# A change to a kernel

A Trainium2 kernel in raw Bass. Each change is traced through the code before it is run; then its result is given, and at the end why.

## The inputs

From the reference program:

~~~python
kernel_name = 'mk_conv_seq_d2_conv_nchw64_r4_22c021'
~~~

The reference program's inputs, by name, type and shape:

~~~text
x: float32 [8, 16, 64, 64]
L0_conv_ln_w: float32 [16]
L0_conv_ln_b: float32 [16]
L0_conv_dw_w: float32 [16, 1, 3, 3]
L0_conv_dw_b: float32 [16]
L0_conv_eca_w1: float32 [1, 1, 3]
L0_conv_eca_w2: float32 [1, 1, 3]
L0_conv_eca_w3: float32 [1, 1, 3]
L0_conv_eca_wc: float32 [1, 3, 3]
L0_conv_wq: float32 [16, 16]
L0_conv_wk: float32 [16, 16]
L0_conv_wv: float32 [16, 16]
L0_conv_down_w: float32 [8, 1, 2, 2]
L0_conv_down_b: float32 [8]
L0_conv_sa_w: float32 [1, 16]
L0_conv_sa_b: float32 [1]
L0_conv_po_w: float32 [16, 16]
L0_conv_po_b: float32 [16]
L1_conv_w_off: float32 [27, 16, 3, 3]
L1_conv_b_off: float32 [27]
L1_conv_w: float32 [16, 16, 3, 3]
L1_conv_b: float32 [16]
L1_conv_gamma: float32 [16]
L1_conv_beta: float32 [16]
~~~

## The kernel

This version passes the check below. Parts that the changes do not touch are left out, as marked.

~~~python
from contextlib import ExitStack
import numpy as np
import concourse.bass as bass
from concourse import mybir
F32 = mybir.dt.float32
BF16 = mybir.dt.bfloat16
ALU = mybir.AluOpType
ACT = mybir.ActivationFunctionType
AX = mybir.AxisListType
B, C, H, W = 8, 16, 64, 64
HW = H * W
P = B * C
WS = 8
NWR = H // WS
# ... lines 15 to 17 left out
HE = H + SHIFT
K1 = WS * WS
K2 = (WS // 2) ** 2
CH = 512
NCH = HW // CH
RPC = CH // W
KK = 9
OC = 3 * KK
PAIRS = B // 2
# ... lines 27 to 29 left out
NBLK = -(-H // NR)
# ... lines 31 to 34 left out
GR = 2
STEPS, SPC = H // 2, RPC // 2
THIRD = KK // 3 * NR
BASES = H + 2
SB, NB = 11, 6
SW = SB * NB
STARTS = (0, 6, 17, 28, 39, 43)
NG, GX = 3, 21
# ... lines 43 to 46 left out
XROWS = H + 2 * PADR + 1
WRING, MIRROR = 9, MS - 1
AHEAD = 6
ARING = 7
AIN = 5
NEG_V = 5
# ... lines 53 to 55 left out
GROUP = 16
XPARTS = ((0, 1), (1, 2), (2, 4), (4, NCH))
XS = (H + 2) * (W + 2)
_WCOLS = [("wq", C), ("wk", C), ("wv", C), ("po", C), ("sa", 1), ("woff", KK * OC), ("w", KK * C),
# ... lines 60 to 62 left out
_CCOLS = [("bmask", B), ("bmod", PAIRS), ("kxadd", 1), ("wide", 7 * B), ("ident", P), ("eps_bn", 1), ("h0", B), ("h1", B), ("ec", C), ("spread", 4 * P), ("eps_ln", 1), ("bmt", P), ("osum", P),
          ("lim", 1), ("plus", 1), ("low", 1), ("high", 1), ("half", 2), ("negh", 2), ("xrow", SW), ("selx", PAIRS * P)]
_GCOLS = [("negx", 1), ("gxg", CH), ("gpick", PAIRS * OC), ("jabs", NBLK * NR), ("yabs", H * KK)]
# ... lines 66 to 76 left out
def constants():
# ... lines 78 to 96 left out
    place = np.concatenate([32 * g + np.arange(OC) for g in range(PAIRS)])
    ch = np.full(P, -1)
    ch[place] = np.arange(PAIRS * OC) % OC
    isx = (ch >= KK) & (ch < 2 * KK)
    put("kxadd", (isx * (ch % 3 - 1.0))[:, None].astype(np.float32))
    s = np.arange(CH) % W
    put_general("gxg", isx[:, None] * s[None].astype(np.float32))
    put_general("gpick", (p[:, None] == place[None]).astype(np.float32))
    put("lim", np.where(isx, XLIM, np.where((ch >= 0) & (ch < KK), float(BR), 1e9))[:, None].astype(np.float32))
    isy = (ch >= 0) & (ch < KK)
    put("low", np.where(isy, -1.0, 1e30)[:, None].astype(np.float32))
    put("high", np.where(isy, 2.0, 1e30)[:, None].astype(np.float32))
    put("plus", (BR - p // GROUP % MS * 1.0)[:, None])
# ... lines 110 to 116 left out
    used = (lane < NG * GX) * 1.0
# ... lines 118 to 126 left out
    y, k = np.meshgrid(np.arange(H), np.arange(KK), indexing="ij")
# ... lines 128 to 131 left out
def build(nc, x, wpack, rpack, boff, consts, gconsts, out):
    ctx = ExitStack()
    with ctx:
# ... lines 135 to 138 left out
        px_dram = nc.dram_tensor("px_scratch", (B, H, KK, W), F32, kind="Internal").ap()
        offd = nc.dram_tensor("offset_rows", (2, H, OC, PAIRS, SW), F32, kind="Internal").ap()
        splitd = nc.dram_tensor("split_rows", (4, 2, P, H + 4, W), BF16, kind="Internal").ap()
        vertd = nc.dram_tensor("vertical_rows", (2 * MS, H + 4, KK, PAIRS, SW), F32, kind="Internal").ap()
        x0t = sb("x0", [P, HW])
# ... lines 144 to 151 left out
        two = sb("two", [P, 2, 2 * CH])
        rs = two[:, 0, CH:CH + P * 2].rearrange("p (h a) -> p h a", h=2)
        small = sb("small", [P, 64])
        neg = sb("neg", [P, 2, CH], BF16)
        ecab = sb("ecab", [B, 128])
        flag = sb("flag", [1, 1], mybir.dt.int32)
        def cutter(name, n):
            region, at = sb(name, [P, n]), [0]
            def cut(k):
                if k is None:
                    at[0] = 0
                    return None
                at[0] += k
                assert at[0] <= n, (name, at[0], n)
                return region[:, at[0] - k:at[0]]
            return cut
        cut = cutter("region", 28204)
        xe = cut(HE * HE)
        qw = cut(HW)
        kw = cut(HW)
        vw = cut(HW)
        kv = cut(NWR * NWR * 2 * K2)
        x1 = cut(HW)
        ye = cut(HE * HE)
        cut(None)
        xs_late = cut(PAIRS // 2 * XS)
        cut(None)
        osam = cut(H * PAIRS * C)
        sxf = cut(KK * 2 * CH // 2)
        cut(8)
        px = sxf.rearrange("p (r a) -> p r a", r=PXR)
        aw = cut(H * KK * NR)
        img = cut(IR * KK * C)
        mk = cut(H * PAIRS * KK)
        cut(None)
        ring = cut(ARING * BASE).rearrange("p (r a) -> p r a", r=ARING)
        wd = cut(NB * PAIRS * (WRING + MIRROR) * C).rearrange("p (b r c) -> p b r c", b=NB * PAIRS, c=C)
        vert, logit = cut(BASE), cut(BASE)
        xst = cut(2 * NB * W).rearrange("p (u b x) -> p u b x", u=2, b=NB)
        xr = cut(4 * KK * SW // 2).bitcast(BF16).rearrange("p (u k s) -> p u k s", u=4, k=KK)
        selx = cut(PAIRS * P // 2).bitcast(BF16).rearrange("p (i m) -> p i m", i=PAIRS)
        cut2 = cutter("region2", PAIRS // 2 * XS + NGC)
# ... lines 194 to 201 left out
        on = cut2(2 * P).rearrange("p (u k) -> p u k", u=2)
        sm = cut2(2 * 3 * 2 * B).rearrange("p (u t k) -> p u t k", u=2, t=3)
        cut2(None)
        xs_soon = cut2(PAIRS // 2 * XS)
# ... lines 206 to 210 left out
        cut2(None)
        cut2(PAIRS // 2 * XS)
        wq = cut2(KK * 32).rearrange("p (v e o) -> p v e o", v=KK, e=2)
        cut2(None)
        cut2(PAIRS // 2 * XS)
        gc = cut2(NGC)
        band_rows = uu[:, 2].rearrange("p o a -> p (o a)").rearrange("p (k a) -> p k a", k=KK)
        def xs_of(g):
            return (xs_soon, xs_late)[g // 2][:, g % 2 * XS:(g % 2 + 1) * XS]
# ... lines 220 to 228 stand in the diff
            return wr[:, WCOL[name][0]:WCOL[name][1]]
        def r_(name):
            return rp[:, RCOL[name][0]:RCOL[name][1]]
        def c_(name, parts=P):
            return cst[0:parts, CCOL[name][0]:CCOL[name][1]]
        def grid(flat, c):
            return flat.rearrange("p (r c) -> p r c", c=c)
        def g_(name, parts=P):
            return gc[0:parts, GCOL[name][0]:GCOL[name][1]]
        ident = c_("ident")
# ... lines 239 to 276 left out
        conv_ready, raw_out, hi_out, res_out, mid_out, lo_out, enc_out, low_ready = [
            sem(n) for n in ("conv_ready", "raw_out", "hi_out", "res_out", "mid_out", "lo_out", "enc_out", "low_ready")]
        part_stored = [sem("part_stored%d" % h) for h in range(2)]
        sel_ready, wq_ready, pad_stored, over_ready = sem("sel_ready"), sem("wq_ready"), sem("pad_stored"), sem("over_ready")
        comp_in, vabs_ready, vsig_ready, vhat_ready, vm_ready, vert_stored = [
            sem(n) for n in ("comp_in", "vabs_ready", "vsig_ready", "vhat_ready", "vm_ready", "vert_stored")]
        xr_in, a_in = [sem("xr_in%d" % u) for u in range(4)], [sem("a_in%d" % u) for u in range(AIN)]
        xst_ready, wd_ready, wd_out = sem("xst_ready"), sem("wd_ready"), sem("wd_out")
        pxr_ready, abs_out, hat_ready, nhat_ready = sem("pxr_ready"), sem("abs_out"), sem("hat_ready"), sem("nhat_ready")
        tap_ready, prod_ready, cv_ready, zr_ready = sem("tap_ready"), sem("prod_ready"), sem("cv_ready"), sem("zr_ready")
# ... lines 287 to 319 left out
                if finish is not None:
                    finish()
                eng.nop()
        block = ctx.enter_context(nc.Block())
        LAST = 2
        XO = (PADR - 1) * (W + 2)
        def store_px(eng, n, u, h):
            for g in range(PAIRS):
                row = 32 * g + KK
# ... lines 329 to 335 stand in the diff
        def _(sp):
            flat_x = x.rearrange("b c h w -> (b c) (h w)")
            for j, (c, d) in enumerate(XPARTS):
                if j == len(XPARTS) - 1:
                    sp.dma_start(cst[:, CFIRST:], consts[:, CFIRST:]).then_inc(k_in, 16)
                sp.dma_start(x0[:, c * CH:d * CH], flat_x[:, c * CH:d * CH]).then_inc(x_in[j], 16)
            sp.wait_ge(pads_ready, 7)
            for par in range(2):
                sp.dma_start(offd[par].rearrange("y k p s -> (y k p s)").rearrange("(p f) -> p f", p=P), xp[:, 0:H * OC * PSW // P]).then_inc(pad_stored, 16)
            for y in (0, H + 2):
                sp.dma_start(vertf[:, y * BASE:(y + 2) * BASE], xp[0:2 * MS, 0:2 * BASE]).then_inc(pad_stored, 16)
                sp.dma_start(splitd[:, :, :, y:y + 2, :].rearrange("c h p y s -> p (c h) (y s)"), neg.rearrange("p h (a s) -> p (h a) s", s=2 * W)).then_inc(pad_stored, 16)
            edges = [0] + [16 * j + 1 for j in range(1, 4)] + [H + 2]
# ... lines 349 to 354 left out
            def load_splits(b):
                for q in range(3):
                    rows = splitd.rearrange("c h p y s -> (c h) p y s").rearrange("a (g k) y s -> (a g) k y s", k=32)
                    k = KK + 3 * (2 - q)
                    sp.dma_start(xr[0:32, b % 4, 3 * q:3 * q + 3, 0:W], rows[:, k:k + 3, b + q, :]).then_inc(xr_in[b % 4], 16)
            def load_weights(b):
                for q in range(3):
                    at = (b + q + 1) * BASE - 3 * PSW * (q + 1)
                    sp.dma_start(ring[:, slot_of(b), 3 * PSW * q:3 * PSW * (q + 1)],
                                 vertf[:, at:at + 3 * PSW].unsqueeze(1).to_broadcast([2 * MS, C, 3 * PSW])).then_inc(a_in[b % AIN], 16)
            def load_compact(t):
                for to, k in ((vert, 0), (logit, 2 * KK)):
                    for par in range(2):
                        rows = offd[par, GROUP * t:GROUP * (t + 1), k:k + KK].rearrange("y k p s -> y (k p s)")
                        sp.dma_start(to[W * par:W * (par + 1), :], rows.unsqueeze(0).to_broadcast([MS, GROUP, BASE])).then_inc(comp_in, 16)
            def store_vertical(t):
                sp.wait_ge(vm_ready, t + 1)
                sp.dma_start(vertf[:, (2 + GROUP * t) * BASE:(2 + GROUP * (t + 1)) * BASE].rearrange("l (y f) -> l y f", y=GROUP), vert).then_inc(vert_stored, 16)
            def store_parts(n, h):
                sp.wait_ge(enc_out, 2 * n + h + 1)
                sp.wait_ge(lo_out, 2 * n + h + 1)
# ... lines 376 to 384 stand in the diff
                    store_parts(n, h)
                if n == 2:
                    for h in range(2):
                        sp.wait_ge(part_stored[h], 96 * 2)
# ... lines 389 to 427 stand in the diff
                        sp.dma_start(xs_of(g)[32 * kx:32 * (kx + 1), 0:XS - kx], xp[32 * g:32 * (g + 1), XO + kx:XO + XS]).then_inc(gc_in, 16)
                sp.dma_start(gc, gconsts).then_inc(gc_in, 16)
                for n in range(NCH):
                    sp.wait_ge(om_out, done(n, 2))
                    store_px(sp, n, n % 2, 0)
                sp.wait_ge(om_ready, done(NCH - 1, 2))
                for u in range(2):
                    sp.wait_ge(px_stored[u], 16 * B * NCH // 2)
                for line in range(0, PXR, GR):
# ... lines 437 to 454 left out
        def _(pool):
# ... lines 456 to 461 left out
            pool.memset(neg[:, :, :], 0.0).then_inc(pads_ready, 1)
# ... lines 463 to 468 left out
            pool.tensor_copy(v1.rearrange("p u w (b c) -> p (u w) b c", b=B)[:, :, :, 0:1],
                             c_("bmask").unsqueeze(1).unsqueeze(3).to_broadcast([P, 4, B, 1])).then_inc(pads_ready, 1)
            pool.wait_ge(w_in, 32)
            for slot, name in ((WQ, "wq"), (WK, "wk"), (WV, "wv"), (PO, "po")):
                pool.tensor_tensor(bd[:, slot, :].rearrange("p (b c) -> p b c", b=B), mid(w_(name), B), end(c_("bmask"), C), ALU.mult).then_inc(wb_ready, 1)
            pool.tensor_tensor(bd[:, SA, :].rearrange("p (b c) -> p b c", b=B), end(c_("bmask"), C),
                               w_("sa").unsqueeze(1).to_broadcast([P, B, C]), ALU.mult).then_inc(wb_ready, 1)
# ... lines 476 to 480 left out
            pool.tensor_copy(xe3[:, H:HE, :], xe3[:, 0:SHIFT, :]).then_inc(ext_ready, 1)
# ... lines 482 to 484 left out
            pool.tensor_tensor(bcol[:, :], bcol[:, :], c_("kxadd"), ALU.add).then_inc(wb_ready, 1)
# ... lines 486 to 490 left out
            def four(i):
                for jj in range(4):
# ... lines 493 to 495 left out
                    pool.tensor_tensor(
                        kb[:, u].rearrange("p w (b k) -> p w b k", b=B),
                        kw[:, bass.ds(n * 2 * K1, 2 * K1)].rearrange("p (w k) -> p w k", w=2).unsqueeze(2).to_broadcast([P, 2, B, K1]),
                        mid(c_("h0"), 2).unsqueeze(3).to_broadcast([P, 2, B, K1]), ALU.mult).then_inc(staged, 1)
                    pool.wait_ge(down_step, 4 * NCH)
                    pool.tensor_tensor(
                        kvb[:, u].rearrange("p w t (b k) -> p (w t) b k", b=B),
                        kv[:, bass.ds(n * 4 * K2, 4 * K2)].rearrange("p (w k) -> p w k", w=4).unsqueeze(2).to_broadcast([P, 4, B, K2]),
                        mid(c_("h1"), 4).unsqueeze(3).to_broadcast([P, 4, B, K2]), ALU.mult).then_inc(staged, 1)
            with pool.Fori(0, NWR - 1) as i:
# ... lines 506 to 508 left out
                rows = x13[:, bass.ds(WS * i + WS, WS), 1:W]
                pool.tensor_tensor(rows, rows, tap1, ALU.add).then_inc(lead_ready, 1)
            four(NWR - 1)
            pool.wait_ge(ye_out, done(31))
            pool.tensor_copy(ye3[:, 0:SHIFT, SHIFT:HE], ye3[:, H:HE, SHIFT:HE]).then_inc(yext_ready, 1)
            pool.wait_ge(yext_ready, 1)
            pool.tensor_copy(ye3[:, 0:H, 0:SHIFT], ye3[:, 0:H, W:HE]).then_inc(yext_ready, 1)
            pool.sem_inc(gx_ready, 2)
            with pool.Fori(0, NCH // 2) as step:
                for u in range(2):
# ... lines 519 to 521 left out
                    pool.tensor_tensor(two[:, u, CH:], two[:, u, CH:], x1[:, bass.ds(n * CH, CH)], ALU.mult).then_inc(gx_ready, 1)
# ... lines 523 to 525 left out
            for u in range(4):
                pool.wait_ge(sel_ready, 4 + u)
                pool.tensor_copy(xr[32:34, u], mid(c_("xrow")[32:34], KK)).then_inc(sel_ready, 1)
            pool.wait_ge(sel_ready, 8)
            pool.tensor_copy(selx[0:34], c_("selx")[0:34].rearrange("p (i m) -> p i m", i=PAIRS)).then_inc(sel_ready, 1)
            pool.wait_ge(sel_ready, 9)
            for u in range(2):
                pool.memset(xst[:, u, :, NG * GX:W], 0.0).then_inc(sel_ready, 1)
            for q in range(KK):
                k = 3 * (2 - q // 3) + q % 3
                pool.tensor_tensor(wq[:, q], mid(w_("w")[:, C * k:C * (k + 1)], 2), end(c_("negh" if q < NEG_V else "half"), C), ALU.mult).then_inc(wq_ready, 1)
# ... lines 537 to 548 stand in the diff
                for blk in range(NB):
                    pool.tensor_copy(xst[:, row % 2, blk, 0:NG * GX].rearrange("p (g x) -> p g x", g=NG),
                                     xp3[:, row:row + 7:3, 1 + STARTS[blk]:1 + GX + STARTS[blk]]).then_inc(xst_ready, 1)
            def masked(t):
# ... lines 553 to 566 stand in the diff
                    two[:, u, :].rearrange("p (r h c) -> p r h c", h=2, c=W)[:, :, h, :],
                    xp3[:, bass.ds(RPC * yc + PADR, RPC), 1:1 + W],
                    c_("bmask")[:, bass.ds(g + h * PAIRS, 1)].unsqueeze(2).to_broadcast([P, RPC, W]),
                    ALU.mult).then_inc(is_ready, 1)
            def difference(g, yc, rows_of_band):
                rows = bass.ds(RPC * yc, RPC)
                pool.tensor_tensor(
                    aw4[:, rows],
                    py4[:, rows, bass.ds(g, 1), :].rearrange("p r g k -> p (r g) k").unsqueeze(3).to_broadcast([P, RPC, KK, NR]),
                    mid(rows_of_band, RPC).unsqueeze(2).to_broadcast([P, RPC, KK, NR]), ALU.subtract).then_inc(ad_ready, 1)
            def modulate(n, g, yc):
                rows = bass.ds(RPC * yc, RPC)
                pool.wait_ge(ar_ready, done(n))
                pool.sem_inc(pool_turn, 1)
                pool.tensor_tensor(
                    aw4[:, rows], aw4[:, rows],
                    mk4[:, rows, bass.ds(g, 1), :].rearrange("p r g k -> p (r g) k").unsqueeze(3).to_broadcast([P, RPC, KK, NR]),
                    ALU.mult).then_inc(aw_ready, 1)
            def folds():
                for b in range(BASES):
                    if b + AHEAD < BASES + MS - 1:
                        windows(b + AHEAD)
                    if b % GROUP == 10 and b // GROUP + 1 < H // GROUP:
                        masked(b // GROUP + 1)
            def general_start():
                pool.memset(img4[:, :, 0:TOP], 0.0).then_inc(zeros_ready, 1)
                pool.memset(img4[:, :, TOP + H:IR], 0.0).then_inc(zeros_ready, 1)
# ... lines 594 to 618 left out
        def _(dve):
# ... lines 620 to 625 left out
            v.tensor_scalar(bd[:, MEAN, :].rearrange("p (b c) -> p b c", b=B), end(c_("bmask"), C), 1.0 / C, None, ALU.mult).then_inc(mean_ready, 1)
            def deviations(n):
                rows = slice(n * RPC, (n + 1) * RPC)
                dve.wait_ge(mu_ready, n + 1)
                v.tensor_tensor(xe3[:, rows, 0:W], x03[:, rows, :], grid(PS[:, 0, :], W), ALU.subtract).then_inc(xc_ready, 1)
# ... lines 631 to 633 left out
            def normalise(n):
                rows = xe3[:, n * RPC:(n + 1) * RPC, 0:W].rearrange("p (c r) w -> p c r w", r=2)
                dve.wait_ge(rb_ready, n + 1)
                v.tensor_tensor(rows, rows, PS[:, 2:6, 0:P].rearrange("p c (r w) -> p c r w", r=2), ALU.mult).then_inc(xn_ready, 1)
            def halve(m):
                dve.wait_ge(v_out, done(2 * m + 1))
                dve.wait_ge(k_out, done(2 * m + 1))
                for tap in range(4):
                    for t, src in enumerate((kw, vw)):
                        o = kv4[:, 2 * NWR * m:2 * NWR * (m + 1), t, :].rearrange("p w (r s) -> p w r s", r=4)
                        s4 = src[:, 2 * m * CH:2 * (m + 1) * CH].rearrange("p (w r a s b) -> p a b w r s", r=4, a=2, s=4, b=2)[:, tap // 2, tap % 2]
                        if tap == 0:
                            ins = v.tensor_scalar(o, s4, w_("down")[:, 0:1], w_("down_b") if t == 0 else 0.0, ALU.mult, ALU.add)
                        else:
                            dve.wait_ge(down_step, 8 * m + 2 * tap - 1 + t)
                            ins = v.scalar_tensor_tensor(o, s4, w_("down")[:, tap:tap + 1], o, ALU.mult, ALU.add)
# ... lines 650 to 667 left out
            def scores(n, u):
# ... lines 669 to 675 left out
                v.tensor_tensor(ee[:, u, 0:B * K1].rearrange("p (b k) -> p b k", b=B), s0,
                                end(sm[:, u, 0, 0:B], K1), ALU.subtract).then_inc(sub_ready, 1)
                v.tensor_tensor(ee[:, u, B * K1:].rearrange("p (b k) -> p b k", b=B), s1,
                                end(sm[:, u, 0, B:2 * B], K2), ALU.subtract).then_inc(sub_ready, 1)
# ... lines 680 to 683 left out
            def normalise_heads(n, u):
                dve.wait_ge(rcp_ready, done(n))
                dve.wait_ge(ot_ready, free(n))
                for hd in range(2):
                    v.tensor_tensor(on[:, u, :].rearrange("p (b c) -> p b c", b=B)[:, :, CS * hd:CS * (hd + 1)],
                                    PS[:, 3, hd * P:(hd + 1) * P].rearrange("p (b c) -> p b c", b=B)[:, :, CS * hd:CS * (hd + 1)],
                                    end(sm[:, u, 2, B * hd:B * (hd + 1)], CS), ALU.mult).then_inc(on_ready, 1)
            taps = [(0, 0)] + [(dy, dx) for dy in (-1, 0, 1) for dx in (-1, 0, 1) if (dy, dx) != (0, 0)]
            def conv_taps(which, i):
                first, last = (isinstance(i, int) and i == e for e in (0, NWR - 1))
                before = 0 if first else (KK - 2) * i
                for t in which:
# ... lines 696 to 701 left out
                    if t == 0:
                        ins = v.tensor_scalar(dst, src, wcol, w_("dw_b"), ALU.mult, ALU.add)
                    else:
# ... lines 705 to 708 left out
                        ins = v.scalar_tensor_tensor(dst, src, wcol, dst, ALU.mult, ALU.add)
# ... lines 710 to 729 left out
            v.reduce_sum(small[:, 48 + NWR:49 + NWR], x1[:, (H - WS) * W:], axis=AX.X).then_inc(eca_step, 1)
# ... lines 731 to 734 left out
            v.tensor_scalar(small[:, 16:32], c_("ec"), small[:, 0:1], None, ALU.mult).then_inc(eca_step, 1)
            dve.wait_ge(eca_sum, 1)
            v.tensor_scalar(ecab[:, 4:20], PS[0:B, 6, 0:C], 1.0 / HW, None, ALU.mult).then_inc(eca_step, 1)
            dve.wait_ge(eca_step, 4)
            steps = 4
            for t in range(3):
                for j, d in enumerate((1, 2, 4)):
# ... lines 742 to 744 left out
                    if t == 0:
                        ins = v.tensor_scalar(zz, src, wc, None, ALU.mult)
                    else:
                        dve.wait_ge(eca_step, steps - 2)
                        ins = v.scalar_tensor_tensor(zz, src, wc, zz, ALU.mult, ALU.add)
                    ins.then_inc(eca_step, 1)
                    steps += 1
            for j in range(3):
                for t in range(3):
# ... lines 754 to 757 left out
                    if j == t == 0:
                        ins = v.tensor_scalar(acc, src, wc, None, ALU.mult)
                    else:
                        ins = v.scalar_tensor_tensor(acc, src, wc, acc, ALU.mult, ALU.add)
# ... lines 762 to 766 left out
            for kx in range(3):
                part, e = slice(32 * kx, 32 * (kx + 1)), 2 * (kx % 2)
                v.tensor_tensor(
                    woff[part].rearrange("p t (b k) -> p t b k", b=2)[:, :, :, 0:OC],
                    w_("woff")[part].rearrange("p (t x k) -> p t x k", t=3, k=OC)[:, :, kx, :].unsqueeze(2).to_broadcast([32, 3, 2, OC]),
                    mid(c_("bmod")[part, e:e + 2], 3).unsqueeze(3).to_broadcast([32, 3, 2, OC]), ALU.mult).then_inc(woff_ready, 1)
            dve.wait_ge(eca_back, 1)
            v.tensor_tensor(small[:, 32:48], PS[:, 6, 32:48], c_("ec"), ALU.mult).then_inc(eca_step, 1)
# ... lines 775 to 778 left out
            def attended(n, u):
                dve.wait_ge(y_used, free(n))
                v.tensor_scalar(grid(two[:, u, 0:CH], W), ye3[:, bass.ds(n * RPC, RPC), 0:W],
                                small[:, 1:2], w_("down_b"), ALU.mult, ALU.add).then_inc(yc_ready, 1)
            def residual(n):
                dve.wait_ge(po_ready, done(n))
                v.scalar_tensor_tensor(xp3[:, n * RPC + PADR:(n + 1) * RPC + PADR, 1:1 + W], grid(PS[:, 2 + n % 4, :], W), w_("po_b"),
                                       x03[:, n * RPC:(n + 1) * RPC, :], ALU.add, ALU.add).then_inc(xl_ready, 1)
            dve.wait_ge(pad_stored, 16 * 6)
            attended(0, 0)
            attended(1, 1)
            for n in range(NCH):
                if n + 2 < NCH:
                    attended(n + 2, n % 2)
                residual(n)
            def split(n, h):
                raw = two[:, n % 2, h * CH:(h + 1) * CH]
                dve.wait_ge(raw_out, 2 * n + h + 1)
# ... lines 797 to 807 stand in the diff
                v.tensor_scalar(rows, rows, 1.0, 1.0, ALU.min, ALU.subtract).then_inc(nhat_ready, 1)
            for n in range(NCH):
                for h in range(2):
                    split(n, h)
            dve.wait_ge(over_ready, 2 * NCH)
            v.reduce_max(small[:, 10:11], small[:, 16:16 + 2 * NCH], axis=AX.X).then_inc(over_ready, 1)
            dve.wait_ge(over_ready, 2 * NCH + 1)
            v.tensor_tensor(small[:, 12:13], small[:, 10:11], c_("lim"), ALU.subtract).then_inc(off_max, 1)
            dve.wait_ge(off_row, 1)
# ... lines 817 to 821 left out
            def products(n, line, u):
                for t in range(3):
                    dve.wait_ge(t_ready, 3 * n + t + 5)
                    v.tensor_tensor(
                        uu[:, 2 * u:2 * u + 2, :, THIRD * t:THIRD * (t + 1)], PS[:, 2 * t:2 * t + 2, 0:THIRD * C].rearrange("p h (a o) -> p h o a", o=C),
                        aw4[:, bass.ds(line, 2), 3 * t:3 * t + 3, :].rearrange("p h k j -> p h (k j)").unsqueeze(2).to_broadcast([P, 2, C, THIRD]),
                        ALU.mult).then_inc(u_ready, 1)
            def totals(line, g):
                return os4[:, bass.ds(line, 2), bass.ds(g, 1), :].rearrange("p y g o -> p y (g o)")
            def interpolate_bases():
                def product(b, k):
# ... lines 833 to 836 left out
                    v.tensor_tensor(part, taps, part, ALU.mult).then_inc(prod_ready, 1)
                def statistics(c):
                    dve.wait_ge(zr_ready, 4 * (c + 1))
                    v.bn_stats(bns[:, 6 * c:6 * (c + 1)], z[:, c * CH:(c + 1) * CH]).then_inc(stats_ready, 1)
                for b in range(BASES):
                    dve.wait_ge(a_in[b % AIN], 48 * (b // AIN + 1))
                    for k in range(3):
                        product(b, k)
                        if b + 1 < BASES:
# ... lines 846 to 849 left out
            def general_start():
                dve.wait_ge(gc_in, 16 * 7)
                for n in range(NCH):
# ... lines 853 to 856 left out
                    for h in range(2):
                        v.scalar_tensor_tensor(two[:, n % 2, h * CH:(h + 1) * CH], PS[:, 2 * h + n % 2, :],
                                               bcol[:, :], g_("gxg"), ALU.add, ALU.add).then_inc(om_out, 1)
# ... lines 860 to 862 left out
                v.tensor_tensor(py4, py4, g_("yabs").rearrange("p (r k) -> p r k", k=KK).unsqueeze(2).to_broadcast([P, H, PAIRS, KK]),
                                ALU.add).then_inc(abs_ready, 1)
            def interpolate(p, g, band):
                dve.wait_ge(aw_ready, p * NCH + NCH + LAST + 1)
                dve.sem_inc(dve_turn, 1)
                with dve.Fori(0, STEPS) as step:
# ... lines 869 to 873 left out
                    v.tensor_reduce(part, uu[:, 0:2], AX.X, ALU.add).then_inc(part_ready, 1)
                    dve.wait_ge(part_ready, n + 1)
                    v.tensor_tensor(totals(2 * step, g), totals(2 * step, g), part, ALU.add).then_inc(os_ready, 1)
            def general_end():
                dve.wait_ge(os_ready, done(NBLK * PAIRS * STEPS - 1))
                dve.sem_inc(ob_ready, 1)
                with dve.Fori(0, NCH) as n:
                    dve.wait_ge(z_ready, done(n))
                    dve.sem_inc(dve_turn, 1)
                    v.bn_stats(bns[:, bass.ds(6 * n, 6)], z[:, bass.ds(n * CH, CH)]).then_inc(stats_ready, 1)
# ... lines 884 to 887 left out
            v.tensor_scalar(small[:, 4:5], PS[:, 6, 0:1], -1.0 / B, None, ALU.mult).then_inc(bn_step, 1)
            dve.wait_ge(bn_step, 1)
            v.tensor_tensor(small[:, 5:6], small[:, 2:3], small[:, 4:5], ALU.add).then_inc(bn_step, 1)
            dve.wait_ge(bn_step, 2)
            v.scalar_tensor_tensor(small[:, 9:10], small[:, 5:6], small[:, 5:6], small[:, 3:4], ALU.mult, ALU.add).then_inc(bn_sq, 1)
# ... lines 893 to 895 left out
            v.tensor_tensor(small[:, 6:7], small[:, 6:7], w_("gamma"), ALU.mult).then_inc(bn_step, 1)
            dve.wait_ge(bn_step, 4)
            v.scalar_tensor_tensor(small[:, 7:8], small[:, 4:5], small[:, 6:7], w_("beta"), ALU.mult, ALU.add).then_inc(bn_aff, 1)
            with dve.Fori(0, 4) as n:
                dve.wait_ge(f_ready, n + 1)
                zc = z[:, bass.ds(n * 1024, 1024)]
                v.tensor_tensor(grid(zc, W), grid(zc, W), xp3[:, bass.ds(n * 16 + PADR, 16), 1:1 + W], ALU.add).then_inc(r_ready, 1)
        @block.scalar
        def _(act):
# ... lines 905 to 909 left out
            for g in range(PAIRS):
                act.dma_start(bcol[32 * g:32 * g + OC, :], boff[OC * g:OC * (g + 1), :]).then_inc(b_in, 16)
# ... lines 912 to 916 left out
            def squares(n):
                act.wait_ge(xc_ready, n + 1)
                act.wait_ge(var_ready, n - 1 if n >= 2 else 0)
                a.activation(grid(two[:, n % 2, 0:CH], W), xe3[:, n * RPC:(n + 1) * RPC, 0:W], ACT.Square).then_inc(sq_ready, 1)
            def deviation(h):
                act.wait_ge(var_ready, 4 * (h + 1))
                a.activation(rs[:, h], PS[:, 1, 0:P], ACT.Sqrt, bias=c_("eps_ln")).then_inc(std_ready, 1)
            def affine(n):
                rows = xe3[:, n * RPC:(n + 1) * RPC, 0:W]
                act.wait_ge(xn_ready, n + 1)
                a.activation(rows, rows, ACT.Identity, bias=w_("ln_b"), scale=w_("ln_w")).then_inc(ln_ready, 1)
            def by_rows(n):
                for j, (dst, s) in enumerate(((kw, k_out), (vw, v_out), (qw, q_out))):
                    act.wait_ge(qkv_ready, 3 * n + j + 1)
                    a.activation(dst[:, n * CH:(n + 1) * CH].rearrange("p (j r c) -> p r j c", j=NWR, r=WS),
                                 PS[:, 6 + (3 * n + j) % 2, :].rearrange("p (r j c) -> p r j c", j=NWR, r=WS), ACT.Copy).then_inc(s, 1)
# ... lines 933 to 949 left out
            def values(n, u):
                act.wait_ge(vt_ready, done(n))
                act.wait_ge(o_ready, free(n))
                for h in range(2):
                    a.activation(v0[64 * h:64 * (h + 1), u, :, :, h, 0:CS],
                                 PS[64 * h:64 * (h + 1), 4, 0:256].rearrange("p (w a b c) -> p w a b c", w=2, a=4, b=2)[:, :, :, h, 0:CS],
                                 ACT.Copy).then_inc(vt_out, 1)
                a.activation(v1[:, u].rearrange("p w (b c) -> p (w b) c", b=B)[:, :, CS:], PS[:, 4, 256:512].rearrange("p (b c) -> p b c", c=C)[:, :, CS:],
                             ACT.Copy).then_inc(vt_out, 1)
# ... lines 959 to 961 left out
            def probs(n, u):
                act.wait_ge(pt_ready, done(n))
                act.wait_ge(o_ready, free(n))
                a.activation(pts[:, u, 0:4, :].rearrange("p t k -> p (t k)"), PS[:, 6, :], ACT.Copy).then_inc(pt_out, 1)
                a.activation(pts[:, u, 4, :], PS[:, 7, 0:P], ACT.Copy).then_inc(pt_out, 1)
            def write(n, row, col):
                act.wait_ge(ot_ready, done(n))
                for_rows = ye3[:, bass.ds(row, WS), col:col + 2 * WS] if not isinstance(row, int) else ye3[:, row:row + WS, col:col + 2 * WS]
                a.activation(for_rows.rearrange("p r (w c) -> p w r c", w=2),
                             PS[:, 5, 0:P].rearrange("p (w r c) -> p w r c", w=2, r=WS), ACT.Copy).then_inc(ye_out, 1)
            act.wait_ge(pads_ready, 7)
            def stage(n, u):
                act.wait_ge(vt_ready, free(n))
                act.sem_inc(act_turn, 1)
                a.activation(qs[:, u], qw[:, bass.ds(n * 2 * K1, 2 * K1)].rearrange("p (w k) -> p w k", w=2), ACT.Copy).then_inc(q_staged, 1)
                a.activation(vs[:, u], vw[:, bass.ds(n * 2 * K1, 2 * K1)].rearrange("p (w k) -> p w k", w=2).unsqueeze(2).to_broadcast([P, 2, 2, K1]),
                             ACT.Copy).then_inc(q_staged, 1)
# ... lines 979 to 982 left out
            def lead(i):
# ... lines 984 to 988 left out
                a.activation(tap1, xe3[:, bass.ds(WS * i - 1, WS), 0:W - 1], ACT.Copy, scale=w_("dw")[:, 0:1]).then_inc(lead_step, 1)
            def row_sum(i):
                act.wait_ge(conv_step, (KK - 2) * (i + 1) + 2)
                act.sem_inc(act_turn, 1)
                rows = x1[:, bass.ds(i * CH, CH)]
                a.activation(rows, rows, ACT.Copy, accum_out=small[:, bass.ds(i + 49, 1)]).then_inc(x1_sum, 1)
# ... lines 995 to 1026 left out
            with act.Fori(0, NCH // 2) as step:
                i = step * 2
                for u in range(2):
# ... lines 1030 to 1032 left out
                    a.activation(two[:, u, CH:], PS[:, u, :], ACT.Sigmoid, bias=r_("sa_b")).then_inc(sg_ready, 1)
            def hats(n, i, loads):
                rows = px[:, GR * i:GR * (i + 1), :].rearrange("p q a -> p (q a)")
                act.wait_ge(px_in[i], 32 * loads)
                act.sem_inc(act_turn, 1)
                a.activation(rows, rows, ACT.Abs, bias=g_("negx")).then_inc(ab_ready, 1)
                act.wait_ge(t_ready, 3 * n + 1)
                act.wait_ge(ab_ready, done(n))
                a.activation(wt[:, i % 2].rearrange("p q k s -> p (q k s)"), rows, ACT.Relu, bias=1.0, scale=-1.0).then_inc(wt_ready, 1)
            def image_chunk(n, yc, u):
                act.wait_ge(im_ready, done(n))
                act.sem_inc(act_turn, 1)
                for b, k in enumerate((3, 3, 2)):
                    a.activation(img4[:, :, bass.ds(RPC * yc + TOP + 3 * b, k), :].rearrange("p k r o -> p r k o"),
                                 PS[:, 4 * u + b, 0:144 * k].rearrange("p (r k o) -> p r k o", k=KK, o=C),
                                 ACT.Copy).then_inc(im_out, 1)
            def hat(n, yc, stage):
                rows = aw4[:, bass.ds(RPC * yc, RPC)].rearrange("p r k j -> p (r k j)")
                act.wait_ge((ad_ready, aa_ready)[stage], done(n) + stage * NR)
                act.sem_inc(act_turn, 1)
                if stage == 0:
                    a.activation(rows, rows, ACT.Abs).then_inc(aa_ready, 1)
                else:
                    a.activation(rows, rows, ACT.Relu, bias=1.0, scale=-1.0).then_inc(ar_ready, 1)
            def weights(p, g, band):
# ... lines 1058 to 1062 left out
                a.activation(band_rows.rearrange("p k (r o) -> p k r o", o=C), img4[:, :, bass.ds(band * NR + TOP, NR), :], ACT.Copy).then_inc(band_ready, 1)
# ... lines 1064 to 1069 left out
            def general_start():
# ... lines 1071 to 1073 left out
                for n in range(NCH):
# ... lines 1075 to 1077 left out
                    for q in range(2):
                        rows, src = slice(n * RPC + 4 * q, n * RPC + 4 * q + 4), PS[:, 4 + q, 0:4 * PAIRS * OC].rearrange("p (r g k) -> p r g k", r=4, k=OC)
                        a.activation(py4[:, rows], src[:, :, :, 0:KK], ACT.Copy).then_inc(py_out, 1)
                        a.activation(mk4[:, rows], src[:, :, :, 2 * KK:3 * KK], ACT.Sigmoid).then_inc(mk_out, 1)
                act.wait_ge(zeros_ready, 2)
                act.wait_ge(py_out, done(NCH - 1, 2))
            def general_end():
                with act.Fori(0, NCH // 2) as step:
                    for u in range(2):
                        n = step * 2 + u
                        act.wait_ge(ot2_ready, done(n))
                        act.sem_inc(act_turn, 1)
                        a.activation(z[:, bass.ds(n * CH, CH)], PS[:, u, :], ACT.Identity, bias=w_("b")).then_inc(z_ready, 1)
            def raw_row(n, h):
                act.wait_ge(conv_ready, 2 * n + h + 1)
                raw = two[:, n % 2, h * CH:(h + 1) * CH]
                if n >= 2:
                    act.wait_ge(enc_out, 2 * n + h - 3)
# ... lines 1096 to 1107 stand in the diff
                a.activation(wd[:, :, row % WRING, :], src, ACT.Copy).then_inc(wd_out, 1)
                if row >= WRING and row % WRING < MIRROR:
                    a.activation(wd[:, :, WRING + row % WRING, :], src, ACT.Copy).then_inc(wd_out, 1)
            def distances(b, k):
                act.wait_ge(pxr_ready, 3 * b + k + 1)
                if b >= 2 and k == 0:
                    act.wait_ge(tap_ready, 3 * (b - 1))
                src = PS[:, 4:6, :].rearrange("p r (i a) -> p (r i) a", i=2)[:, :, 0:VS]
                a.activation(hb[:, b % 2, k].rearrange("p i v s -> p i (v s)"), src, ACT.Abs).then_inc(abs_out, 1)
            def hats_part(b, k):
                act.wait_ge(abs_out, 3 * b + k + 1)
                rows = hb[:, b % 2, k].rearrange("p i v s -> p i (v s)")[:, :, NEG_V * 2 * SB:]
                a.activation(rows, rows, ACT.Relu, bias=1.0, scale=-1.0).then_inc(hat_ready, 1)
            def vertical(t, part):
                act.wait_ge(comp_in, 64 * (t + 1))
                if part == 0:
                    a.activation(logit, logit, ACT.Sigmoid).then_inc(vsig_ready, 1)
                elif part == 1:
                    a.activation(vert, vert, ACT.Abs, bias=c_("plus")).then_inc(vabs_ready, 1)
                else:
                    act.wait_ge(vabs_ready, t + 1)
                    a.activation(vert, vert, ACT.Relu, bias=1.0, scale=-1.0).then_inc(vhat_ready, 1)
            for n in range(NCH):
                for h in range(2):
                    raw_row(n, h)
                for h in range(2):
# ... lines 1134 to 1140 stand in the diff
            for k in range(3):
                distances(0, k)
                hats_part(0, k)
            def hats_ahead():
                m = 0
                for b in range(BASES):
                    for k in range(3):
                        if b + 1 < BASES:
                            distances(b + 1, k)
                            hats_part(b + 1, k)
                        if k == 0 and b + AHEAD < BASES + MS - 1:
                            turned_row(b + AHEAD, 6)
# ... lines 1153 to 1155 left out
                    t, part = (b + 11) // GROUP, (b + 11) % GROUP
                    if 1 <= t < H // GROUP and part < 3:
                        vertical(t, part)
                conv_out(m)
            def conv_out(m):
                act.wait_ge(cv_ready, m + 1)
                if m == 0:
                    for h in range(2):
                        act.wait_ge(part_stored[h], 96 * NCH)
# ... lines 1165 to 1167 left out
            a.activation(small[:, 6:7], PS[:, 6, 1:2], ACT.Sqrt, bias=c_("eps_bn"), scale=1.0 / B).then_inc(bn_std, 1)
# ... lines 1169 to 1173 left out
        def _(pe):
# ... lines 1175 to 1180 left out
            def means(n):
# ... lines 1182 to 1186 left out
                mm(PS[:, 0, :], bd[:, MEAN, :], x0[:, n * CH:(n + 1) * CH]).then_inc(mu_ready, 1)
# ... lines 1188 to 1289 left out
            mm(PS[0:B, 6, 0:C], c_("bmask"), small[:, 16:32]).then_inc(eca_sum, 1)
# ... lines 1291 to 1294 left out
            def gate(n):
# ... lines 1296 to 1298 left out
                mm(PS[:, u, :], bd[:, SA, :], two[:, u, 0:CH]).then_inc(gate_ready, 1)
                if n >= 4:
                    pe.wait_ge(xl_ready, done(n - 4))
                mm(PS[:, 2 + n % 4, :], bd[:, PO, :], two[:, u, 0:CH], stop=False).then_inc(y_used, 1)
            gate(0)
            gate(1)
            for n in range(NCH):
                pe.wait_ge(gx_ready, done(n))
                mm(PS[:, 2 + n % 4, :], bd[:, PO, :], two[:, n % 2, CH:], start=False).then_inc(po_ready, 1)
# ... lines 1308 to 1329 left out
            def replicate(b, k):
# ... lines 1331 to 1335 left out
                ins.then_inc(pxr_ready, 1)
# ... lines 1337 to 1367 left out
            def taps_bases():
                def tap(b, k):
# ... lines 1370 to 1374 left out
                    for blk in (2 * k, 2 * k + 1):
                        for pair in range(2):
                            for r, e in ((0, 0), (1, 1), (0, 1), (1, 0)):
                                part, i, at = slice(W * r, W * r + NG * GX), 2 * pair + e, SB * (blk % 2)
# ... lines 1379 to 1382 left out
                def conv(m, part):
                    split = [ky for ky in range(3) if slot_of(2 * m + ky) == ARING - 1] or [1]
# ... lines 1385 to 1391 left out
                    for kx in range(3):
                        q = 3 * (2 - ky) + kx
                        for first, n, at in (((slot, 2, 0),) if slot + 2 <= ARING else ((slot, 1, 0), (0, 1, W))):
# ... lines 1395 to 1398 left out
                    if part == 2:
                        ins.then_inc(cv_ready, 1)
                pe.wait_ge(wq_ready, KK)
                for b in range(BASES):
                    pe.wait_ge(wd_out, turned_rows(max(AHEAD - 1, b + MS - 1)))
                    for k in range(3):
                        tap(b, k)
                        if b + 1 < BASES:
                            replicate(b + 1, k)
                        if k == 0 and b + AHEAD < BASES + MS - 1:
                            turned_row(b + AHEAD, 6, b + AHEAD - 1)
# ... lines 1410 to 1413 left out
                for part in range(3):
                    conv(H // 2 - 1, part)
            def general_start():
                pe.wait_ge(gc_in, 16 * 7)
                for n in range(NCH + 1):
# ... lines 1419 to 1422 left out
                    if n >= 1:
# ... lines 1424 to 1427 left out
                        for r in range(RPC):
                            for h in range(2):
                                q, line = r % 2, 2 * (r // 2) + h
                                ins = mm(PS[64 * q:64 * (q + 1), 4 + line // 4, (line % 4) * PAIRS * OC:(line % 4 + 1) * PAIRS * OC],
                                         two[:, m % 2, h * CH + r * W:h * CH + (r + 1) * W], g_("gpick"))
# ... lines 1433 to 1457 left out
            mm(PS[:, 6, 0:1], c_("osum"), small[:, 2:3]).then_inc(bn_mean, 1)
            pe.wait_ge(bn_sq, 1)
            mm(PS[:, 6, 1:2], c_("osum"), small[:, 9:10]).then_inc(bn_var, 1)
def kernel(**inputs):
# ... lines 1462 to 1475 left out
    rows = {"w1": a[L0 + "eca_w1"], "w2": a[L0 + "eca_w2"], "w3": a[L0 + "eca_w3"], "wc": a[L0 + "eca_wc"], "sa_b": a[L0 + "sa_b"]}
    consts, sel = constants()
    arrays = {
        "x": a["x"],
        "wpack": np.tile(np.concatenate([parts[n] for n, _ in _WCOLS], axis=1), (B, 1)),
        "rpack": np.concatenate([rows[n].reshape(1, -1) for n, _ in _RCOLS], axis=1),
# ... lines 1482 to 1490 left out
~~~

## The check

Each version is built for the chip and then run in the instruction-level simulator with its race detector on. The run must end, and the outputs must be finite and agree with the reference within bounds. A version can fail by a data race, a semaphore race, a deadlock, NaN or inf, wrong values, a read of memory that it has not written, or a refusal by the build. The simulator fills memory that was never written with NaN and refuses most reads of bytes that still belong to an earlier tile. The race detector takes semaphore waits and drains, with what follows from them, as order. Queue order serves between TensorE's matmuls and transposes, except in the row-tile case below; on another engine it does not order a compute instruction's write after an earlier compute instruction's read, whatever the distance. It also counts as data races, when nothing orders them, two engines on one PSUM bank and 32-partition quadrant, reads included; two matmuls from different row tiles of one tiling mode into one bank and quadrant; and two Pool instructions in which different Q7 cores both read or both write the same 16 partitions, the cores being counted from each operand's start partition. A wait on an engine's compute instruction covers its earlier compute instructions. Most reads of SBUF or PSUM bytes last written under another tensor's name are refused, padding included.

## Change 1, to the kernel above

~~~diff
--- before.py
+++ after.py
@@ -220,9 +220,13 @@
         py = x0t[:, 0:H * PAIRS * KK]
         x0 = x0t[:, :]
         z = x0t[:, :]
-        rr = x0t[:, 0:2 * CH].rearrange("p (h a) -> p h a", h=2)
-        offt = x0t[:, 2 * CH:4 * CH].rearrange("p (h a) -> p h a", h=2)
-        qt = x0t[:, 4 * CH:8 * CH].bitcast(BF16).rearrange("p (h c a) -> p h c a", h=2, c=4)
+        cut(None)
+        cut(PAIRS // 2 * XS)
+        early = cut(8 * CH)
+        scratch = [x0t[:, 0:8 * CH], early]
+        rr = [s[:, 0:2 * CH].rearrange("p (h a) -> p h a", h=2) for s in scratch]
+        offt = [s[:, 2 * CH:4 * CH].rearrange("p (h a) -> p h a", h=2) for s in scratch]
+        qt = [s[:, 4 * CH:8 * CH].bitcast(BF16).rearrange("p (h c a) -> p h c a", h=2, c=4) for s in scratch]
         bns = two[:, 0, CH + P:CH + P + 6 * NCH]
         PS = ctx.enter_context(nc.psum_tensor("PS", [P, 8, 512], F32))
         def w_(name):
@@ -329,7 +333,7 @@
                 eng.dma_start(px_dram[g + h * PAIRS, bass.ds(n * RPC, RPC)].rearrange("r k c -> k r c"),
                               two[row:row + KK, u, h * CH:(h + 1) * CH].rearrange("p (r c) -> p r c", c=W)).then_inc(px_stored[u], 16)
         def slot_of(b):
-            return (b + 4) % ARING
+            return (b + ARING - 1) % ARING
         def turned_rows(row):
             return row + 1 + max(0, row // WRING - 1) * MIRROR + (min(row % WRING + 1, MIRROR) if row >= WRING else 0)
         @block.sync
@@ -376,9 +380,9 @@
                 rows = slice(2 + RPC * n, 2 + RPC * (n + 1))
                 for g in range(PAIRS):
                     sp.dma_start(offd[g % 2, RPC * n:RPC * (n + 1), :, 2 * h + g // 2, 0:W].rearrange("y k s -> k y s"),
-                                 offt[32 * g:32 * g + OC, h].rearrange("p (y s) -> p y s", s=W)).then_inc(part_stored[h], 16)
-                sp.dma_start(splitd[0:3, h, :, rows, :].rearrange("c p y s -> p c (y s)"), qt[:, h, 0:3]).then_inc(part_stored[h], 16)
-                sp.dma_start(splitd[3, h, KK:P, rows, :].rearrange("p y s -> p (y s)"), qt[0:P - KK, h, 3]).then_inc(part_stored[h], 16)
+                                 offt[n % 2][32 * g:32 * g + OC, h].rearrange("p (y s) -> p y s", s=W)).then_inc(part_stored[h], 16)
+                sp.dma_start(splitd[0:3, h, :, rows, :].rearrange("c p y s -> p c (y s)"), qt[n % 2][:, h, 0:3]).then_inc(part_stored[h], 16)
+                sp.dma_start(splitd[3, h, KK:P, rows, :].rearrange("p y s -> p (y s)"), qt[n % 2][0:P - KK, h, 3]).then_inc(part_stored[h], 16)
             sp.wait_ge(pad_stored, 16 * 6)
             for n in range(NCH):
                 for h in range(2):
@@ -389,39 +393,39 @@
                     load_compact(0)
                     for b in range(4):
                         load_splits(b)
-                if n == 5:
+                if n == 6:
                     store_vertical(0)
-                if n == 6:
-                    sp.wait_ge(vert_stored, 16)
-                    for b in range(3):
-                        load_weights(b)
+            sp.wait_ge(vert_stored, 16)
+            load_weights(0)
             for h in range(2):
                 sp.wait_ge(part_stored[h], 96 * NCH)
             for b in range(4):
                 sp.wait_ge(xr_in[b], 48)
-            for b in range(3):
-                sp.wait_ge(a_in[b], 48)
+            sp.wait_ge(a_in[0], 48)
             def load_px(g, y, line):
                 for h in range(2):
                     sp.dma_start(px[W * h:W * (h + 1), line:line + GR, :].rearrange("p r a -> p (r a)"),
                                  px_dram[bass.ds(g + h * PAIRS, 1), bass.ds(y, GR)].rearrange("b r k c -> b (r k c)").to_broadcast([W, GR * KK * W])
                                  ).then_inc(px_in[line // GR], 16)
             def rows_ahead():
-                for b in range(3, BASES):
-                    t = (b + 12) // GROUP
-                    if b % GROUP == 4 and t < H // GROUP:
+                load_weights(1)
+                load_weights(2)
+                for b in range(BASES):
+                    t = (b + 14) // GROUP
+                    if b + 4 < BASES:
+                        sp.wait_ge(pxr_ready, 3 * (b + 1))
+                        load_splits(b + 4)
+                    if b % GROUP == 2 and t < H // GROUP:
                         sp.wait_ge(vert_stored, 16 * t)
                         load_compact(t)
-                    if b % GROUP == GROUP - 1 and (b + 1) // GROUP < H // GROUP:
-                        store_vertical((b + 1) // GROUP)
-                        sp.wait_ge(vert_stored, 16 * ((b + 1) // GROUP + 1))
-                    if b >= ARING:
-                        sp.wait_ge(cv_ready, (b - ARING) // 2 + 1)
-                    load_weights(b)
-                    if 4 <= b + 1 < BASES:
-                        sp.wait_ge(pxr_ready, 3 * (b - 2))
-                        if b + 1 >= 4:
-                            load_splits(b + 1)
+                    if b % GROUP == 12 and b // GROUP + 1 < H // GROUP:
+                        store_vertical(b // GROUP + 1)
+                    if b + 3 < BASES:
+                        if (b + 3) % GROUP == 0:
+                            sp.wait_ge(vert_stored, 16 * min((b + 3) // GROUP + 1, H // GROUP))
+                        if b + 3 >= ARING:
+                            sp.wait_ge(cv_ready, (b + 3 - ARING) // 2 + 1)
+                        load_weights(b + 3)
             def general_start():
                 for g in range(2):
                     for kx in range(3):
@@ -537,12 +541,12 @@
             def residual_part(n, h):
                 raw = two[:, n % 2, h * CH:(h + 1) * CH]
                 pool.wait_ge(hi_out, 2 * n + h + 1)
-                pool.tensor_tensor(rr[:, h], raw, qt[:, h, 0], ALU.subtract).then_inc(res_out, 1)
+                pool.tensor_tensor(rr[n % 2][:, h], raw, qt[n % 2][:, h, 0], ALU.subtract).then_inc(res_out, 1)
             def low_part(n, h):
                 pool.wait_ge(mid_out, 2 * n + h + 1)
-                if n >= 1:
-                    pool.wait_ge(part_stored[h], 96 * n)
-                pool.tensor_tensor(qt[:, h, 2], rr[:, h], qt[:, h, 1], ALU.subtract).then_inc(lo_out, 1)
+                if n >= 2:
+                    pool.wait_ge(part_stored[h], 96 * (n - 1))
+                pool.tensor_tensor(qt[n % 2][:, h, 2], rr[n % 2][:, h], qt[n % 2][:, h, 1], ALU.subtract).then_inc(lo_out, 1)
             def windows(row):
                 if row >= 2:
                     pool.wait_ge(wd_ready, row - 1)
@@ -553,14 +557,16 @@
                 pool.wait_ge(vhat_ready, t + 1)
                 pool.wait_ge(vsig_ready, t + 1)
                 pool.tensor_tensor(vert, vert, logit, ALU.mult).then_inc(vm_ready, 1)
+            windows(0)
+            windows(1)
             for n in range(NCH):
+                if 3 <= n < AHEAD + 1:
+                    windows(n - 1)
                 for h in range(2):
                     residual_part(n, h)
                 for h in range(2):
                     low_part(n, h)
-                if n >= 2:
-                    windows(n - 2)
-                if n == 4:
+                if n == 5:
                     masked(0)
             def stage(g, yc, u, h):
                 pool.tensor_tensor(
@@ -797,11 +803,11 @@
                 v.tensor_scalar(neg[:, h], raw, c_("low"), None, ALU.is_ge).then_inc(low_ready, 1)
                 v.tensor_reduce(small[:, 16 + 2 * n + h:17 + 2 * n + h], raw, AX.X, ALU.max, apply_absolute_value=True).then_inc(over_ready, 1)
                 dve.wait_ge(low_ready, 4 * n + 2 * h + 1)
-                if n >= 1:
-                    dve.wait_ge(part_stored[h], 96 * n)
-                v.scalar_tensor_tensor(qt[:, h, 3], raw, c_("high"), neg[:, h], ALU.is_ge, ALU.add).then_inc(low_ready, 1)
+                if n >= 2:
+                    dve.wait_ge(part_stored[h], 96 * (n - 1))
+                v.scalar_tensor_tensor(qt[n % 2][:, h, 3], raw, c_("high"), neg[:, h], ALU.is_ge, ALU.add).then_inc(low_ready, 1)
                 dve.wait_ge(low_ready, 4 * n + 2 * h + 2)
-                v.scalar_tensor_tensor(offt[:, h], qt[:, h, 3], -float(NG), raw, ALU.mult, ALU.add).then_inc(enc_out, 1)
+                v.scalar_tensor_tensor(offt[n % 2][:, h], qt[n % 2][:, h, 3], -float(NG), raw, ALU.mult, ALU.add).then_inc(enc_out, 1)
             def negative_hats(b, k):
                 dve.wait_ge(abs_out, 3 * b + k + 1)
                 rows = hb[:, b % 2, k, :, 0:NEG_V]
@@ -1096,12 +1102,12 @@
                     act.wait_ge(lo_out, 2 * n + h - 3)
                 a.activation(raw, PS[:, 2 * h + n % 2, :], ACT.Identity, bias=bcol[:, :]).then_inc(raw_out, 1)
                 act.wait_ge(raw_out, 2 * n + h + 1)
-                if n >= 1:
-                    act.wait_ge(part_stored[h], 96 * n)
-                a.activation(qt[:, h, 0], raw, ACT.Copy).then_inc(hi_out, 1)
+                if n >= 2:
+                    act.wait_ge(part_stored[h], 96 * (n - 1))
+                a.activation(qt[n % 2][:, h, 0], raw, ACT.Copy).then_inc(hi_out, 1)
             def middle_part(n, h):
                 act.wait_ge(res_out, 2 * n + h + 1)
-                a.activation(qt[:, h, 1], rr[:, h], ACT.Copy).then_inc(mid_out, 1)
+                a.activation(qt[n % 2][:, h, 1], rr[n % 2][:, h], ACT.Copy).then_inc(mid_out, 1)
             def turned_row(row, bank):
                 act.wait_ge(wd_ready, row + 1)
                 src = PS[:, bank, 0:NB * PAIRS * C].rearrange("p (b c) -> p b c", c=C)
@@ -1134,7 +1140,7 @@
                     middle_part(n, h)
                 if n >= 2:
                     turned_row(n - 2, 6 + n % 2)
-                if n == 4:
+                if n == 5:
                     for part in range(3):
                         vertical(0, part)
             act.wait_ge(conv_ready, 2 * NCH)
~~~

### Trace

1. The hunks, in order.
   - Hunk 1 adds `early`, a `region` slice of 8*CH columns at `PAIRS // 2 * XS`, and turns `rr`, `offt` and `qt` into pairs indexed by `n % 2`.
   - Hunk 2 changes `slot_of` from `(b + 4) % ARING` to `(b + ARING - 1) % ARING`.
   - Hunk 3 makes `store_parts` read `offt[n % 2]` and `qt[n % 2]`; semaphores `part_stored[h]`.
   - Hunk 4 moves `store_vertical(0)` to n == 6, loads only weights 0 before the branch, and reorders `rows_ahead`; semaphores `vert_stored`, `a_in`, `xr_in`, `comp_in`.
   - Hunks 5 and 6 (Pool) index the pair, relax `low_part` to `part_stored[h] >= 96 * (n - 1)` for n >= 2, and move `windows` earlier and `masked(0)` to n == 5.
   - Hunk 7 (DVE `split`) and hunk 8 (ACT `raw_row`) relax their waits the same way; `middle_part` indexes the pair.
   - Hunk 9 moves `vertical(0, ...)` to n == 5.

2. Space of `early`. XS = 66*66 = 4356, so `early` covers columns 8712 to 12808 of 28204. In the attention layout xe is 0–4624, qw 4624–8720, kw 8720–12816. `early` therefore covers the tail of qw and most of kw. Their readers are ACT `stage`, Pool `four` and DVE `halve`, which feed PE and then `ye_out`; `four(NWR - 1)` is followed by `pool.wait_ge(ye_out, done(31))`, and attended rows, `xl_ready` and `conv_ready` come later still. The first `early` write is at n = 1 behind `conv_ready`. All slices belong to tensor `region`, so no foreign name is read. This closes.

3. `early` against the ring. BASE = 9*264 = 2376, so ring slots 3, 4 and 5 overlap `early` (8712/2376 = 3.67, 12808/2376 = 5.39). `slot_of(0)` = 6, columns 14256–16632, clear of it. `load_weights(1)` and `(2)` take slots 0 and 1 after `sp.wait_ge(part_stored[h], 96 * NCH)`. Later slots follow on the same SP stream. wd starts at 16632. No overlap arises while the stores read `early`.

4. Moved `windows`. `windows(0)` and `windows(1)` read xp rows 0,3,6 and 1,4,7, and write xst at 25992–26760, inside the former ye. The existing `memset(xst...)` writes only the last column of each block there earlier on Pool, not the columns that `windows` writes. The ordering of xp rows depends on left-out lines 523–525; the printed lines show no fault. At n = 3 `windows(2)` waits `wd_ready` 1, given by PE's turned row 0. ACT consumes that row at n = 2 and nothing at Pool n = 3 feeds it. Trips n = 3..6 issue rows 2..5, and `folds` resumes at 6. No cycle shows.

5. `rows_ahead`. At b = 2, t = 1 the compact load waits `vert_stored` 16. ACT does `vertical(1, ...)` at b = 5..7, Pool `masked(1)` at b = 10, the store comes at b = 12, and b = 13 waits 32 before loading base 16. The last, b = 61, waits min(5, 4)*16 = 64, which the fourth store meets. Weights b + 3 wait `pxr_ready` 3*(b + 1) in trips that still load splits, later than before. `load_splits(b + 4)` reuses slot b % 4 after all three replicates of base b. This closes on the printed lines.

6. Buffer reuse for rr and raw. `residual_part(2, h)` waits `hi_out`. ACT's `raw_row(2, h)` waited `lo_out` 2*2+h-3 = h + 1, so the n = 0 read of rr by `low_part` is finished, and `middle_part(0)` precedes on ACT and is covered by the same wait. raw also waits `enc_out` h + 1. neg is closed by `low_ready`. These hold.

7. Does the relaxed `part_stored` wait still identify its batch? In `store_parts(n, h)` four offset stores and two split stores each do `.then_inc(part_stored[h], 16)`, 96 per batch. Before the change, producing batch 1 needed `part_stored[h] >= 96`, since `if n >= 1` waited 96*n in ACT, DVE and Pool. Hence batch 0 had landed before batch 1 could be issued, and one batch per semaphore was in flight.

8. After the change, n = 1 has no such wait. ACT writes `qt[1][:, h, 0]`, Pool writes part 2, DVE writes part 3 and `offt[1]`, all without touching `part_stored`. SP issues batch 1 once `enc_out` and `lo_out` reach 2*1 + h + 1 = 3 + h. The SP loop runs `store_parts(n, h)` for successive n, and its first `part_stored` wait comes only at n == 2, after batch 2 is issued. So batches 0 and 1 of one h can be in flight together.

9. At n = 2 ACT waits `part_stored[h] >= 96 * (2 - 1)` = 96. The value can reach 96 by batch 0's six DMAs, or by a mixture, for instance five of batch 0 (80) and one of batch 1 (16). Could SP's queue keep them apart? The Trainium skill page on DMA states that completion is not FIFO per issuing engine, and that two DMAs in flight sharing one semaphore can let a wait pass before the first has landed, asking for one semaphore per in-flight slot. Queue order does not close it.

10. Could another chain close it? Batch 1's gates are `enc_out`, fed by `raw_out` and `low_ready`, and `lo_out`, fed by `hi_out`, `res_out` and `mid_out`. None at n = 1 goes through `part_stored`. The same holds in the middle: n = 5 waits 96*4 while batch 4, produced after a wait for 96*3, may be incrementing beside batch 3. At n = 7 the wait is 576 with batches 5 and 6 open. SP's own wait for 96*2 at n == 2 also has batches 1 and 2 open, where the old gating had proved batch 1 landed.

11. The consequence on data: if the wait passes early, ACT overwrites `qt[0][:, h, 0]` while batch 0's store may still be reading it. The primary event is the ambiguous wait; the overwrite follows from it. The vertical reorder on ACT and Pool at n = 5 matches `store_vertical(0)` at n = 6 and adds nothing.

12. Weighing. Space, slot shift, reordering and window counts hold on the printed lines. The pair of buffers keeps one semaphore per h while two batches are now allowed in flight, so waits of 96*(n - 1) can be met by different increments. That is present in the program's order whatever the timing. The forecast is that the race detector reports a semaphore race on `part_stored`, with a data race on `qt` a less likely first report.

Verdict before the run: it fails with a semaphore race (chance of passing: 6 in 100).

### Result

The version failed with a semaphore race.

~~~text
SemaphoreRace: Activation (I-4450) waits for semaphore $174 part_stored0 >= 96, which can be met by SP (I-119) (incremented it to 16), SP (I-120) (incremented it to 32), SP (I-121) (incremented it to 48), SP (I-122) (incremented it to 64), SP (I-123) (incremented it to 80), SP (I-124) (incremented it to 96) and also by SP (I-120) (incremented it to 32), SP (I-121) (incremented it to 48), SP (I-122) (incremented it to 64), SP (I-123) (incremented it to 80), SP (I-124) (incremented it to 96), SP (I-135) (incremented it to 112): on hardware the wait may pass after either.
~~~

## Trying a fix

Steps 8 and 9 found this: Activation's `part_stored0 >= 96` can count I-135 (batch 1) in place of I-119 (batch 0). A repair must order batch n's increments after batch n - 1's. A wait in `store_parts` does that for every waiter and `h`, and keeps both buffers.

~~~diff
--- before.py
+++ after.py
@@ -378,4 +378,6 @@
                 sp.wait_ge(enc_out, 2 * n + h + 1)
                 sp.wait_ge(lo_out, 2 * n + h + 1)
+                if n >= 1:
+                    sp.wait_ge(part_stored[h], 96 * n)
                 rows = slice(2 + RPC * n, 2 + RPC * (n + 1))
                 for g in range(PAIRS):
~~~

SP issues batch n only after all 96 * n earlier increments of that `h`, so every wait on `part_stored[h]` has one set of increments that can meet it. No cycle arises: the new wait depends only on DMAs already issued, and the producers still need only batch n - 2. The totals of 96 * NCH stay. The remaining risk is a second fault among the earlier `windows`, the ring order or left-out lines; the printed lines show none. Chance of passing: 84 in 100.

The patched version passed the check.

The run confirms that the patched version passes the check; it was not run on a chip. The patch cures the fault for both values of `h`, but adds more order than the buffers need: SP holds batch n until batch n - 1 of that `h` has landed, so two batches of one `h` no longer store together. Production still overlaps the previous batch's stores. The wait for 96 * 2 at n == 2 is now already met inside `store_parts(2, h)`. The order that the try says a repair must give is needed only while the batches of one `h` share a semaphore: a semaphore for each buffer of each `h`, with its waits recounted, would also end the mixture. No other printed place needs mending.

## Why change 1 failed

The message says that the wait may pass after either set of increments. The Trainium skill's DMA page gives the reason: completion is not FIFO per issuing engine, so a count reached by two DMAs in flight does not say which has landed. An increment that a `>=` wait does not count is safe when it is ordered after the wait or after the increments that the wait counted.

Before the change, the producers' wait for `96 * n` gave that order: batch n could not be issued until the earlier batches had landed. A chip would be exposed too, since the wait could pass while a store of batch 0 still reads its buffer, which batch 2 overwrites; that page measured such early passes. The overwrite itself was not run.

The trace in hindsight. Steps 7 to 9 decided it, and the message shows the very mixture that step 9 gives as its example. Steps 2 and 4 leaned partly on left-out lines: the attention readers of the space under `early`, the `xp` ordering and PE's turned row. The patched version keeps `early`, the `slot_of` change and the reordered windows, so the simulator found no fault there. Step 10's further ambiguous waits, 384 at n = 5, 576 at n = 7 and SP's 192, follow from the same code; the message names only the n = 2 wait on `part_stored0`.

To carry over. When a staging buffer for DMA stores is doubled and its reuse wait is relaxed by one batch, check whether two batches can now increment one semaphore; if so, give each buffer its own count, or make the issue of a batch wait until the previous one has landed.
